# Modulated state-mixing layer followed by top-two routed experts with shared expert

A Trainium2 kernel in raw Bass, and a series of changes to it. Each change is traced through the code, then its result is given.

The kernel takes 2048 tokens as 16 tiles of 128, handled in 8 pairs. Each engine runs its own `body(it, lo, hi)` as a software pipeline: normalisation, state mixing, shared expert and routing of different pairs overlap, and semaphore counts alone order the engines. For each routed pair the sync engine reloads token rows into `hrow`, the vector engine writes row numbers into `idx4`, and the pool scatters the rows into `xs` with four indirect DMAs of 16 counts each. Later sections of `steps` run the expert products over `xs`, store results in `ys`, and gather them per token for the weighted sum.

## The inputs

The reference program's inputs, by name, type and shape:

~~~text
L0_attn_x: float32 [1, 2048, 512]
L0_attn_B: float32 [256, 512]
L0_attn_C: float32 [512, 256]
L0_attn_D: float32 [512]
L0_ffn_gate_w: float32 [8, 512]
L0_ffn_router_bias: float32 [8]
L0_ffn_W1: float32 [8, 512, 352]
L0_ffn_W3: float32 [8, 512, 352]
L0_ffn_W2: float32 [8, 352, 512]
L0_ffn_sw1: float32 [704, 512]
L0_ffn_sw3: float32 [704, 512]
L0_ffn_sw2: float32 [512, 704]
L0_c: float32 [1, 512]
L0_wmod: float32 [512, 3072]
~~~

## The kernel

This version passes the check below. Parts that the changes do not touch are left out, as marked.

~~~python
from contextlib import ExitStack
import concourse.bass as bass
from concourse import mybir
F32 = mybir.dt.float32
F32R = mybir.dt.float32r
BF16 = mybir.dt.bfloat16
I32 = mybir.dt.int32
U32 = mybir.dt.uint32
ALU = mybir.AluOpType
ACT = mybir.ActivationFunctionType
AX = mybir.AxisListType
P = 128
T, D, N, F, E = 2048, 512, 256, 352, 8
KD, KN = D // P, N // P
NT = T // P
NP = NT // 2
KF = -(-F // P)
FP = KF * P
UP = 2 * F
WSZ = KD * UP + KF * D
WDN = KD * UP
PIECES = [(0, WDN // 2), (WDN // 2, WDN), (WDN, WSZ)]
NW = len(PIECES)
SMAX = 2 * T // P + E
SMIN = 2 * T // P
R = T + P
KR, KM, KB = 12, 6, 9
UPA = UP + E
SH = KD * E
SHARED_A, SHARED_B = E + 1, E
CB = 2
NB = 2 * CB
EPS = 1e-5
BIG = 3.0e38
# ... lines 35 to 41 left out
CW = _at
TB_ROW, TB_OFF = 0, SMAX
TB_NEED = TB_OFF + SMAX + 1
TB_ORDER = TB_NEED + SMAX + 1
TB_FIN = TB_ORDER + E + 2
TB_ITERS = TB_FIN + E + 2
TB_JEND = TB_ITERS + 1
TB_PAR = TB_ITERS + 2
TBW = TB_PAR + E + 4
def build(nc, x, ccol, wmod, bt, ct, dvec, gwt, rb, w_all, consts, out):
    hs = nc.dram_tensor("hs_rows", (T, D), F32, kind="Internal").ap()
    xs = nc.dram_tensor("xs_rows", (E * R + P, D), F32, kind="Internal").ap()
    ys = nc.dram_tensor("ys_rows", (SMAX * P, D), F32, kind="Internal").ap()
    with ExitStack() as ctx:
        def sb(name, shape, dt=F32):
            return ctx.enter_context(nc.sbuf_tensor(name, shape, dt))
        def sem(name):
            return ctx.enter_context(nc.semaphore(name))
        bank = [ctx.enter_context(nc.psum_tensor(f"bank{i}", [P, 512], F32)) for i in range(8)]
        cst = sb("cst", [P, CW])
        def const(name):
            return cst[:, COL[name][0]:COL[name][1]]
        ident = const("ident")
        tri_b = sb("tri_b", [P, P], BF16)
# ... lines 66 to 190 left out
        s_shi = sem("s_shi")
        s_slo = sem("s_slo")
        s_xa, s_xb, s_xd = sem("s_xa"), sem("s_xb"), sem("s_xd")
        s_at = sem("s_at")
        s_x1 = sem("s_x1")
        s_u = sem("s_u")
        s_h2 = sem("s_h2")
        s_nat = sem("s_nat")
        s_h2T = sem("s_h2T")
        s_lg = sem("s_lg")
        s_gwh, s_gwl = sem("s_gwh"), sem("s_gwl")
        s_sc = sem("s_sc")
        s_rt = sem("s_rt")
        s_hrow = [sem("s_hrow"), sem("s_hrow_last")]
        s_w2g = sem("s_w2g")
        s_scat = sem("s_scat")
        s_rank = sem("s_rank")
        s_row, s_tab = sem("s_row"), sem("s_tab")
        s_pad = sem("s_pad")
        w_hi, w_raw, w_ready = [sem(f"w_hi{k}") for k in range(NW)], sem("w_raw"), sem("w_ready")
        q = {}
        for sec in "ASC":
            for n in ("xt", "xhi", "xlo", "up", "silu", "g", "gt", "ghi", "glo", "dn", "y", "idx"):
                q[sec, n] = sem(f"{n}_{sec}")
            q[sec, "xin"] = [sem(f"xin{j}_{sec}") for j in range(2)]
# ... lines 216 to 218 left out
        s_by, s_bx, s_bidx = sem("s_by"), sem("s_bx"), sem("s_bidx")
        s_brow = [sem(f"s_brow{t}") for t in range(NB)]
        s_b1, s_b2, s_b3, s_b4, s_bout = (sem(n) for n in ("s_b1", "s_b2", "s_b3", "s_b4", "s_bout"))
        block = ctx.enter_context(nc.Block())
        WM = [1, 0, 2, 4, 3, 5]
        SLOT, LOADED, MBANK = [0, 1, 2, 0, 1, 0], [16, 16, 16, 32, 32, 48], [0, 1, 0, 1, 7, 7]
# ... lines 225 to 232 left out
        def value(eng, v):
            if isinstance(v, int):
                return v
            at[0] += 1
            reg = eng.alloc_register(f"value{at[0]}")
            eng.reg_mov(reg, v)
            return reg
        def of_slot_a(w, w_a, k):
            a, b = PIECES[k]
            if k < NW - 1:
                h = KD // (NW - 1)
                return w_a[:, h * k:h * k + h, E:UPA], raw[:, a:b].rearrange("p (k c) -> p k c", c=UP)
            return w[:, SH + a:SH + b], raw[:, a:b]
        def pairs_of_b(eng):
            return eng.value_load(ti[0:1, TB_ITERS:TB_ITERS + 1], min_val=NP - 2, max_val=SMAX // 2 - 2) + 2
        def h2_bank(lo, j):
            return bank[(6, 4)[j]] if lo > NP else bank[4 + j]
        def live(lag, lo, hi):
            return lo - lag >= 0 and hi - lag < NP
        def routes(lo, hi):
            return lo - 4 >= 0 and hi - 4 < NP
        def steps(eng, step, known, unrolled=False):
            for i in range(CB):
                for j in range(2):
                    step(i, j, None, "B")
            iters = known()
            for i in range(CB, CB + 2):
                for j in range(2):
                    step(i, j, None, "S")
            with eng.Fori(CB + 2, iters + CB) as i:
                for j in range(2):
                    step(i, j, None, "S")
            first = NP - 1 if unrolled else CB + 2
            for c in range(CB, first):
                for j in range(2):
# ... lines 268 to 276 left out
        def _(sp):
# ... lines 278 to 283 left out
            def tiles(g):
                sp.dma_start(x_all[:, 4 * g:4 * g + 4, :], x_v[g]).then_inc(l_x[g], 16)
# ... lines 286 to 296 left out
            def shared(k):
                a, b = PIECES[k]
                sp.dma_start(raw[:, a:b], w_all[SHARED_A * P:(SHARED_A + 1) * P, a:b]).then_inc(l_w0[k], 16)
            shared(0)
            shared(1)
# ... lines 302 to 310 left out
                         zrow[:, :].unsqueeze(1).to_broadcast([P, SMAX - SMIN, D])).then_inc(s_pad, 16)
            sp.dma_start(xs[E * R:, :], zrow[:, :]).then_inc(s_pad, 16)
            sp.dma_start(xs[0:E * R, :].rearrange("(e r) d -> r e d", r=R)[0:P],
                         zrow[:, :].unsqueeze(1).to_broadcast([P, E, D])).then_inc(s_pad, 16)
            sp.wait_ge(s_mod, 6)
            for g in range(2, 4):
                tiles(g)
            def load(src, j, row):
                sp.dma_start(xin[:, j, :], src[bass.ds(row, P), :]).then_inc(q["S", "xin"][j], 16)
            def body(it, lo, hi):
                if lo == NP + 2:
                    sp.wait_ge(s_nat, NP * 16)
                    sp.wait_ge(s_h2T, NP)
                    for t in range(2):
                        load(hs, t, t * P)
                    sp.wait_ge(s_xd, NP)
                    sp.dma_start(hrow[1], hs[(NP - 1) * 2 * P:NP * 2 * P, :].rearrange("(b p) d -> p b d", p=P)
                                 ).then_inc(s_hrow[1], 16)
                if routes(lo, hi):
                    p = it - 4
                    left = value(sp, p * 64)
                    sp.wait_ge(s_nat, p * 16 + 16)
                    if lo > 4:
                        sp.wait_ge(s_scat, left)
                    sp.dma_start(hrow[0], hs[bass.ds(p * 2 * P, 2 * P), :].rearrange("(b p) d -> p b d", p=P)
                                 ).then_inc(s_hrow[0], 16)
                if live(2, lo, hi):
                    p = it - 2
                    sp.wait_ge(s_h2, p * 2 + 2)
                    sp.dma_start(hs[bass.ds(p * 2 * P, 2 * P), :].rearrange("(b p) d -> p b d", p=P),
                                 h2[:, :, :]).then_inc(s_nat, 16)
            sp.wait_ge(s_a12, 3)
            sp.wait_ge(s_colT, 1)
            iterations(sp, body)
            def next_b(s, j):
                row = row_of(s * 2 + (j + 3))
                sp.wait_ge(q["S", "xt"], s * 2 + (j + 2 + NB))
                load(xs, 1 - j, row)
            def next_c(s, j, tile):
                sp.wait_ge(q["S", "xt"], s * 2 + (j + 2 + NB))
                load(hs, 1 - j, tile * P)
            def row_of(n):
                return sp.value_load(ti[0:1, bass.ds(n + TB_ROW, 1)], min_val=0, max_val=E * R)
            def store_y(s, j):
                sp.wait_ge(q["S", "y"], s * 2 + (j + 1))
                sp.dma_start(ys[bass.ds(s * (2 * P) + j * P, P), :], ybuf[:, j, :]).then_inc(q["S", "ydma"][j], 16)
            def store_out(c, j):
                sp.wait_ge(s_c4, (c - CB) * 2 + (j + 1))
                sp.dma_start(out[bass.ds(c * (2 * P) + j * P, P), :], ybuf[:, j, :]).then_inc(q["C", "ydma"][j], 16)
            def store_first(t):
                sp.wait_ge(s_b4, t + 1)
                sp.dma_start(out[t * P:(t + 1) * P, :], rowb[t][:, 1, :]).then_inc(s_bout, 16)
            for t in range(2, NB):
                sp.wait_ge(q["S", "xt"], t - 1)
                load(hs, t % 2, t * P)
            sp.wait_ge(s_pad, 48)
            sp.wait_ge(s_scat, 64 * NP)
            sp.wait_ge(s_row, 1)
            for n in range(3):
                row = row_of(n)
                sp.wait_ge(q["S", "xt"], NB - 1 + n)
                load(xs, n % 2, row)
            sp.wait_ge(s_tab, 1)
            iters = pairs_of_b(sp)
            next_b(0, 0)
            next_b(0, 1)
# ... lines 377 to 401 left out
            for j in range(2):
                sp.wait_ge(q["C", "ydma"][j], 16 * (NP - CB))
            sp.wait_ge(s_bout, 16 * NB)
        @block.gpsimd
        def _(pool):
            pool.memset(eps_t[:, :], EPS).then_inc(pchain, 1)
            pool.memset(mhalf[:, :], -0.5).then_inc(pchain, 1)
            pool.memset(zrow[:, :], 0.0).then_inc(pchain, 1)
            pool.memset(mone[:, :], -1.0).then_inc(s_mone, 1)
            pool.wait_ge(pchain, 3)
            def fetch_raw(row):
                pool.dma_start(raw[:, :], w_all[bass.ds(row * P, P), :]).then_inc(w_raw, 16)
            def fetch(row, off, pieces=range(NW)):
                for k in pieces:
                    a, b = PIECES[k]
                    pool.dma_start(whi[:, bass.ds(off + (SH + a), b - a)], w_all[bass.ds(row * P, P), a:b],
                                   max_dma_last_dim=8192).then_inc(w_hi[k], 16)
            def load(n, row, off, used):
                fetch_raw(row)
                pool.wait_ge(q["S", "up"], used)
                fetch(row, off, (0, 1))
                pool.wait_ge(s_bidx, 1)
                low(n, off, (0, 1))
                pool.wait_ge(q["S", "dn"], used)
                fetch(row, off, (2,))
                low(n, off, (2,))
            def hi_part(k, slot_free):
                a, b = PIECES[k]
                slot_free()
                pool.dma_start(whi[:, SH + a:SH + b], w_all[0:P, a:b], max_dma_last_dim=8192).then_inc(w_hi[k], 16)
            def low(n, off, pieces=range(NW)):
                raw_there, hi_there = value(pool, n * 16), value(pool, n * 16)
                for k in pieces:
                    a, b = PIECES[k]
                    pool.wait_ge(pchain, 3)
                    if k == 0:
                        pool.wait_ge(w_raw, raw_there)
                    pool.wait_ge(w_hi[k], hi_there)
                    pool.tensor_tensor(wlo[:, bass.ds(off + (SH + a), b - a)], raw[:, a:b],
                                       whi[:, bass.ds(off + (SH + a), b - a)].bitcast(F32),
                                       ALU.subtract).then_inc(w_ready, 1)
            def times_d(p):
                pool.wait_ge(s_t, p * 2 + 2)
                pool.wait_ge(s_xd, p)
                for j in range(2):
                    pool.tensor_tensor(tmpa[:, j, :], tbuf[:, j, :], a12[:, 0, :], ALU.mult).then_inc(s_xa, 1)
            def with_d(p):
                pool.wait_ge(s_xa, p * 2 + 2)
                for j in range(2):
                    pool.tensor_tensor(tmpa[:, j, :], tmpa[:, j, :], a12[:, 1, :], ALU.add).then_inc(s_xb, 1)
                pool.wait_ge(s_xb, p * 2 + 2)
                xp = x_all[:, bass.ds(p * 2, 2), :]
                pool.tensor_tensor(xp, xp, tmpa[:, :, :], ALU.add).then_inc(s_xd, 1)
            def first_root(it, lo):
                pool.wait_ge(s_st1, it * 2 + 2)
                if lo > 0:
                    pool.wait_ge(s_mone, 1)
                    pool.tensor_tensor(neg1[:, :], mv1[:, :, 0], mone[:, :], ALU.mult).then_inc(s_neg1, 1)
                pool.tensor_tensor(ve1[:, :], mv1[:, :, 1], eps_t[:, :], ALU.add).then_inc(s_ve1, 1)
                pool.wait_ge(s_ve1, it + 1)
                if lo > 0:
                    pool.wait_ge(s_t, it * 2)
                pool.tensor_tensor(rs1[:, :], ve1[:, :], mhalf[:, :], ALU.pow).then_inc(s_rs1, 1)
                if lo > 0:
                    pool.wait_ge(s_neg1, it)
                    pool.wait_ge(s_rs1, it + 1)
                    pool.tensor_tensor(nm1[:, :], neg1[:, :], rs1[:, :], ALU.mult).then_inc(s_nm1, 1)
            def body(it, lo, hi):
                if lo == 2:
                    times_d(1)
                    first_root(it, lo)
                if live(2, lo, hi):
                    p = it - 2
                    pool.wait_ge(s_st2, p * 2 + 2)
                    pool.tensor_tensor(ve2[:, :], mv2[:, :, 1], eps_t[:, :], ALU.add).then_inc(s_ve2, 1)
                    pool.wait_ge(s_ve2, p + 1)
                    if lo > 2:
                        pool.wait_ge(s_h2, p * 2)
                    pool.tensor_tensor(rs2[:, :], ve2[:, :], mhalf[:, :], ALU.pow).then_inc(s_rs2, 1)
                if live(0, lo, hi) and lo != 2:
                    first_root(it, lo)
                if lo == 2:
                    with_d(1)
                if lo > 2 and live(0, lo, hi):
                    times_d(it)
                    with_d(it)
                if lo == hi == 3:
                    pool.wait_ge(w_ready, NW)
                    fetch_raw(SHARED_B)
                    fetch(SHARED_B, WSZ)
                if lo in (NP, NP + 1):
                    pool.wait_ge(s_h2, (lo - 2) * 2 + 2)
                    low(1, WSZ, [[0, 1], [2]][lo - NP])
                if lo == NP + 2:
                    pool.wait_ge(w_ready, 2 * NW)
                    for t in range(2):
                        pool.wait_ge(q["S", "xin"][t], 16)
                    fetch_raw(0)
                def scatter(p, last):
                    landed, known = 16 if last else value(pool, p * 16 + 16), value(pool, p * KR + KR)
                    pool.wait_ge(s_fold, 1)
                    pool.wait_ge(s_hrow[last], landed)
                    pool.wait_ge(s_rt, known)
                    for j in range(2):
                        for k in range(2):
                            pool.indirect_dma_start(
                                xs[:, :], bass.IndirectOffsetOnAxis(ap=idx4[last][:, 2 * j + k:2 * j + k + 1], axis=0),
                                hrow[last][:, j, :], None).then_inc(s_scat, 16)
                if lo == NP + 2:
                    hi_part(0, lambda: pool.wait_ge(q["A", "up"], NT))
                    hi_part(1, lambda: None)
                if routes(lo, hi):
                    scatter(it - 4, 0)
                if lo == NP + 2:
                    scatter(it - 3, 1)
                    hi_part(2, lambda: pool.wait_ge(q["A", "dn"], NT))
            body(0, 0, 0)
            pool.wait_ge(s_t, 2)
            pool.wait_ge(s_modc, 1)
            for j in range(2):
                pool.tensor_tensor(tmpa[:, j, :], tbuf[:, j, :], mods[:, 1, :], ALU.mult).then_inc(s_xa, 1)
            body(1, 1, 1)
            pool.wait_ge(s_xa, 2)
            pool.wait_ge(s_modc, 2)
            for j in range(2):
                pool.tensor_tensor(tmpa[:, j, :], tmpa[:, j, :], mods[:, 0, :], ALU.add).then_inc(s_xb, 1)
            pool.wait_ge(s_ga, 1)
            pool.wait_ge(l_attn, 32)
            pool.tensor_tensor(a12[:, 0, :], dbc, mods[:, 2, :], ALU.mult).then_inc(s_a12, 1)
            pool.wait_ge(s_a12, 1)
            pool.wait_ge(s_xb, 2)
            for j in range(2):
                pool.tensor_tensor(tmpa[:, j, :], tmpa[:, j, :], a12[:, 0, :], ALU.mult).then_inc(s_xu, 1)
            pool.wait_ge(s_xu, 2)
            pool.tensor_tensor(x_all[:, 0:2, :], x_all[:, 0:2, :], tmpa[:, :, :], ALU.add).then_inc(s_xd, 1)
            pool.tensor_tensor(a12[:, 1, :], a12[:, 0, :], mods[:, 0, :], ALU.mult).then_inc(s_a12, 1)
            pool.wait_ge(s_a12, 2)
            pool.tensor_tensor(a12[:, 0, :], a12[:, 0, :], mods[:, 1, :], ALU.mult).then_inc(s_a12, 1)
# ... lines 540 to 570 left out
            def gather(c, j):
                m = (c - CB) * 2 + j
                known, used = value(pool, m * 2 + 2), value(pool, m - 1)
                pool.wait_ge(s_tab, 1)
                pool.wait_ge(q["C", "idx"], known)
                if not (isinstance(c, int) and c == CB):
                    pool.wait_ge(s_c2, used)
                for k, dst in ((0, tbuf), (1, xtf)):
                    pool.indirect_dma_start(dst[:, j, :], None, ys[:, :],
                                            bass.IndirectOffsetOnAxis(ap=idx[j][k][:, :], axis=0)
                                            ).then_inc(s_gath[j], 16)
            def gather_first(t, k):
                pool.wait_ge(s_bidx, 1)
                pool.indirect_dma_start(rowb[t][:, k, :], None, ys[:, :],
                                        bass.IndirectOffsetOnAxis(ap=idxb[:, 2 * t + k:2 * t + k + 1], axis=0)
                                        ).then_inc(s_brow[t], 16)
            for j in range(2):
                gather(CB, j)
            for c in range(CB + 1, NP):
                for j in range(2):
                    gather(c, j)
                    n = (c - CB - 1) * 2 + j
                    if n < 2 * NB:
                        gather_first(n // 2, n % 2)
        @block.scalar
        def _(act):
            def high(i, j, src):
                act.wait_ge(q["S", "xt"], i * 2 + (j + 1))
                act.activation(xbh[:, j, :], src[:, :], ACT.Copy).then_inc(q["S", "xhi"], 1)
            def high_a(p, lo):
                act.wait_ge(s_h2T, p + 1)
                if lo > 3:
                    act.wait_ge(q["A", "up"], p * 2)
# ... lines 604 to 626 left out
            def first_weights(k):
                a, b = PIECES[k]
                act.wait_ge(l_w0[k], 16)
                if k == NW - 1:
                    act.wait_ge(s_w2g, 1)
                act.activation(*of_slot_a(whi, whi_a, k), ACT.Copy).then_inc(s_w0, 1)
            def turned(p, lo):
                act.wait_ge(s_tT, p + 1)
                if lo > 1:
                    act.wait_ge(s_stp, p)
                for j in range(2):
                    act.activation(thi[:, :, j * P:j * P + P],
                                   bank[2 + j][:, :].rearrange("p (k m) -> p k m", k=KD),
                                   ACT.Copy).then_inc(s_thi, 1)
            def normalise(it):
                act.wait_ge(s_nm1, it)
                act.wait_ge(s_tT, it)
                act.wait_ge(s_xa, it * 2)
                for j in range(2):
                    xt = x_all[:, bass.ds(it * 2 + j, 1), :].rearrange("p a d -> p (a d)")
                    act.activation(tbuf[:, j, :], xt, ACT.Identity, bias=nm1[:, j:j + 1],
                                   scale=rs1[:, j:j + 1]).then_inc(s_t, 1)
            def states(p, lo):
                act.wait_ge(s_stp, p + 1)
                if lo > 1:
                    act.wait_ge(s_slo, p)
                else:
                    act.wait_ge(s_fold, 1)
                for n in range(KN):
                    act.activation(st[:, n, :], bank[6][:, n * 2 * P:(n + 1) * 2 * P], ACT.Tanh,
                                   bias=bsa[:, n:n + 1]).then_inc(s_tanh, 1)
                act.wait_ge(s_tanh, p * 2 + 2)
                if lo > 1:
                    act.wait_ge(s_at, p)
                act.activation(shi[:, :, :], st[:, :, :], ACT.Copy).then_inc(s_shi, 1)
            def body(it, lo, hi):
                if live(1, lo, hi):
                    turned(it - 1, lo)
                if live(3, lo, hi):
                    p = it - 3
                    if lo < NP + 2:
                        high_a(p, lo)
                    if lo > NP:
                        scores(p - 1)
                    if lo == 3:
                        first_weights(2)
                    hidden(p, 0, lo)
                if live(1, lo, hi):
                    states(it - 1, lo)
                if live(0, lo, hi):
                    normalise(it)
                if live(3, lo, hi):
                    hidden(it - 3, 1, lo)
                    if lo < NP:
                        scores(it - 3)
            act.wait_ge(l_small, 32)
            act.activation(sil[:, :], c_in[:, :], ACT.Silu).then_inc(s_sil, 1)
            def modulation(i):
                m = WM[i]
                act.wait_ge(s_mod, i + 1)
                act.activation(mods[:, m, :], bank[MBANK[i]][:, :], ACT.Identity,
                               bias=const("ones")[:, 0:1] if m in (1, 4) else zrow[:, 0:1]).then_inc(s_modc, 1)
            act.wait_ge(pchain, 3)
            def magnitude(i):
                act.wait_ge(s_sign, 1 if i == 2 else 2)
                act.activation(mods[:, WM[i], :], bank[MBANK[i]][:, :], ACT.Abs, scale=2.0).then_inc(s_abs, 1)
            modulation(0)
# ... lines 694 to 696 left out
            magnitude(2)
            states(0, 1)
            act.wait_ge(s_cga, KN)
            act.activation(chi[:, :, :], cga[:, :, :], ACT.Copy).then_inc(s_chi, 1)
            modulation(3)
            first_weights(0)
            turned(1, 2)
            first_weights(1)
            modulation(4)
            normalise(2)
            states(1, 2)
            magnitude(5)
            act.wait_ge(l_gate, 32)
            act.activation(whi_a[:, :, 0:E], gw[:, :, :], ACT.Copy).then_inc(s_gwh, 1)
            iterations(act, body, 3)
            def result(i, j):
                act.wait_ge(q["S", "dn"], i * 2 + (j + 1))
                if isinstance(i, int) and i == CB:
                    act.wait_ge(s_scat, 64 * NP)
                else:
                    act.wait_ge(q["S", "ydma"][j], (i - CB) * 16)
                act.activation(ybuf[:, j, :], bank[5 + j][:, :], ACT.Copy).then_inc(q["S", "y"], 1)
            def step(i, j, c, sec):
                first, last = sec == "B" and i + j == 0, sec == "C" and isinstance(c, int) and c * 2 + j == NT - 1
                early = sec == "B" and i == 0
                def next_high():
                    if not first:
                        act.wait_ge(q["S", "up"], i * 2 + j)
                    high(i + j, 1 - j, bank[j])
                if not last and not early:
                    next_high()
                act.wait_ge(q["S", "up"], i * 2 + (j + 1))
# ... lines 729 to 748 left out
        def _(pe):
# ... lines 750 to 756 left out
            def modulation(i):
                pe.wait_ge(l_wm[SLOT[i]], LOADED[i])
                for k in range(KD):
                    mm = pe.matmul(bank[MBANK[i]][:, :], silb[k], ring[SLOT[i]][:, k, :],
                                   start=(k == 0), stop=(k == KD - 1))
                mm.then_inc(s_mod, 1)
# ... lines 763 to 776 left out
            def transposes(dst, src):
                for k in range(KD):
                    mm = pe.transpose(dst[:, k * P:(k + 1) * P], src[:, k * P:(k + 1) * P], ident)
                return mm
            def up(sec, i, j, off, there=None):
                xh, xl = (xah, xal) if sec == "A" else (xbh, xbl)
                pe.wait_ge(q[sec, "xlo"], i * 2 + (j + 1))
# ... lines 784 to 797 left out
                mm.then_inc(q[sec, "up"], 1)
            def down(sec, i, j, off, to, there=None):
                pe.wait_ge(q[sec, "glo"], i * 2 + (j + 1))
                if there:
# ... lines 802 to 818 left out
            def turn_t(p, lo):
# ... lines 820 to 827 left out
                mm.then_inc(s_tT, 1)
            def states(p, lo):
                pe.wait_ge(s_thi, p * 2 + 2)
                pe.wait_ge(s_tlo, p * 2 + 2)
                if lo > 1:
                    pe.wait_ge(s_tanh, p * 2)
                for n in range(KN):
                    t = slice(n * P, (n + 1) * P)
                    mm = product(bank[6][:, n * 2 * P:(n + 1) * 2 * P],
                                 [(bhi[:, k, t], blo[:, k, t], thi[:, k, :], tlo[:, k, :]) for k in range(KD)])
                mm.then_inc(s_stp, 1)
            def attention(p, lo):
                pe.wait_ge(s_slo, p + 1)
                if lo > 2:
                    pe.wait_ge(s_x1, p * 2)
# ... lines 843 to 861 left out
            def body(it, lo, hi):
# ... lines 863 to 895 left out
                if live(3, lo, hi):
                    pe.wait_ge(q["A", "xlo" if lo > NP else "xhi"], (it - 3) * 2 + 2)
                    pe.wait_ge(q["A", "g"], (it - 3) * 2 + 1)
                    turn_g(bank[4]).then_inc(q["A", "gt"], 1)
# ... lines 900 to 934 left out
            state_bias()
            pe.wait_ge(s_blo, 1)
            states(0, 1)
            pe.wait_ge(s_modc, 2)
# ... lines 939 to 959 left out
            def step(i, j, c, sec):
# ... lines 961 to 988 left out
                else:
                    if isinstance(i, int):
                        if CB * 2 >= i * 2 + j - 2 > 0:
                            pe.wait_ge(s_by, i * 2 + j - 2)
                        elif i * 2 + j - 2 > 0:
                            pe.wait_ge(q["S", "y"], i * 2 + j - 2 - NB)
                    elif c is None or isinstance(c, int) and (c - CB) * 2 + j <= 2:
                        pe.wait_ge(q["S", "y"], i * 2 + (j - 2 - NB))
                    else:
                        pe.wait_ge(q["C", "y"], c * 2 + (j - 2 - NB))
                    down("S", i - 1 + j, 1 - j, before, 5, 2 * NW if before is WSZ else need_dn[1 - j])
                if sec == "B" and i + j == CB:
# ... lines 1001 to 1011 left out
            iters = steps(pe, step, lambda: pairs_of_b(pe))
            pe.wait_ge(q["C", "y"], NT - 2 - NB)
            down("S", iters + (NP - 1), 1, pe.snap(off_b[1], min_val=0, max_val=WSZ), 5)
        @block.vector
        def _(dve):
# ... lines 1017 to 1026 left out
            for k in range(KD):
                dve.tensor_scalar(silb[k], const("ones"), sil[:, k:k + 1], None, ALU.mult).then_inc(s_silb, 1)
            def guard(i, sign, done):
                g, m = bank[MBANK[i]][:, :], mods[:, WM[i], :]
                dve.wait_ge(s_mod, i + 1)
                dve.tensor_scalar(sign, g, 0.0, 0.5, ALU.is_ge, ALU.subtract).then_inc(s_sign, 1)
                dve.wait_ge(s_sign, 1 if i == 2 else 2)
                dve.wait_ge(s_abs, 1 if i == 2 else 2)
                dve.scalar_tensor_tensor(m, m, 0.5, sign, ALU.max, ALU.mult).then_inc(done, 1)
            first8 = const("io")[:, 0:E]
# ... lines 1037 to 1049 left out
            def finish_a(p, j, lo):
                dve.wait_ge(q["A", "dn"], p * 2 + (j + 1))
                xt = x_all[:, bass.ds(p * 2 + j, 1), :].rearrange("p a d -> p (a d)")
                dve.tensor_tensor(xt, bank[j][:, :], xt, ALU.add).then_inc(q["A", "y"], 1)
            def route(p, lo, *which):
                pair = bass.ds(p * 2, 2)
                others = sel[:, :, :].unsqueeze(2).to_broadcast([P, 2, E, E])
                own = sel[:, :, :].unsqueeze(3).to_broadcast([P, 2, E, E])
                for n in which:
                    if n == 0:
                        dve.wait_ge(s_sc, p + 1)
                        ins = dve.tensor_tensor(sel[:, :, :], sc[:, pair, :],
                                                rbias[:, :].unsqueeze(1).to_broadcast([P, 2, E]), ALU.add)
                    else:
                        dve.wait_ge(s_rt, p * KR + n)
                    if n == 1:
                        ins = dve.tensor_tensor(ahead[:, :, :, E:2 * E], others, own, ALU.is_equal)
                    if n == 2:
                        ins = dve.tensor_tensor(ahead[:, :, :, 0:E], others, own, ALU.is_gt)
                    if n == 3:
                        ins = dve.tensor_tensor(ahead[:, :, :, E:2 * E], ahead[:, :, :, E:2 * E],
                                                lower[:, :, :].unsqueeze(1).to_broadcast([P, 2, E, E]), ALU.mult)
                    if n == 4:
                        ins = dve.tensor_reduce(rank[:, :, :], ahead[:, :, :, :], AX.X, ALU.add)
                    if n == 5:
                        ins = dve.tensor_scalar(mask[:, :, :], rank[:, :, :], 2.0, None, ALU.is_lt)
                    if n == 6:
                        ins = dve.tensor_tensor(oh[:, pair, :, :], rank[:, :, :].unsqueeze(2).to_broadcast([P, 2, 2, E]),
                                                which2, ALU.is_equal)
                    if n == 7:
                        dve.wait_ge(s_rank, p + 1)
                        ins = dve.tensor_tensor(rc[:, :, :], bank[7][:, 2 * E:4 * E].rearrange("p (t e) -> p t e", e=E),
                                                rbase[:, :].unsqueeze(1).to_broadcast([P, 2, E]), ALU.add)
                    if n == 8:
                        ins = dve.tensor_tensor(rbase[:, :], bank[7][:, 4 * E:5 * E], rbase[:, :], ALU.add)
                    if n == 9:
                        ins = dve.tensor_tensor(ra[:, :, :, :], rc[:, :, :].unsqueeze(2).to_broadcast([P, 2, 2, E]),
                                                oh[:, pair, :, :], ALU.mult)
                    if n == 10:
                        ins = dve.tensor_reduce(pos[:, pair, :], ra[:, :, :, :], AX.X, ALU.add)
                    if n == 11:
                        last = isinstance(p, int) and p == NP - 1
                        if lo > 4 and not last:
                            dve.wait_ge(s_scat, p * 64)
                        rows_of_pair = idx4[last][:, :].rearrange("p (t k) -> p t k", k=2)
                        with nc.allow_low_precision(reason="whole numbers under 2**24"):
                            ins = dve.tensor_reduce(rows_of_pair, ra[:, :, :, :], AX.X, ALU.add)
                    ins.then_inc(s_rt, 1)
            r0 = slice(0, 1)
            S, J = SMAX, E + 2
            one = const("ones")[r0, 0:E]
            tl0 = tl[r0, :]
            total, last_n = cum[r0, E - 1:E], ordn[:, E - 1:E]
            steps_c = const("steps")[r0, :]
            def over(v, n):
                return v[r0, :].unsqueeze(1).to_broadcast([1, n, E])
            def per(c, n):
                return c.unsqueeze(2).to_broadcast([1, n, E])
# ... lines 1108 to 1113 left out
            def table_rows():
# ... lines 1115 to 1136 left out
                dve.scalar_tensor_tensor(ti[:, TB_ROW:TB_ROW + S], steps_c, float(P), tr[:, :],
                                         ALU.mult, ALU.add).then_inc(s_row, 1)
            def table_rest():
                link(dve.tensor_scalar(tqi[:, :], tq[:, :], 0.0, None, ALU.add), False)
                link(dve.tensor_scalar(ti[:, TB_NEED:TB_NEED + S], tq[:, 0:S], float(NW), 2.0 * NW,
                                       ALU.mult, ALU.add), False)
                link(dve.tensor_scalar(ti[:, TB_NEED + S:TB_NEED + S + 1], last_n, float(NW), 2.0 * NW,
                                       ALU.mult, ALU.add), False)
                link(dve.tensor_scalar(ev[:, :], const("even")[r0, :], total, None, ALU.is_lt))
                link(dve.tensor_scalar(tqi[:, :], tqi[:, :], 1, None, ALU.bitwise_and), False)
                link(dve.tensor_reduce(tr[:, 0:1], ev[:, :], AX.X, ALU.add), False)
                link(dve.tensor_tensor(done, over(ordn, J), per(const("jseq")[r0, :], J), ALU.is_lt), False)
                link(dve.tensor_tensor(used, over(ordn, J), per(const("jseq0")[r0, :], J), ALU.is_le))
                link(dve.tensor_scalar(ti[:, TB_OFF:TB_OFF + S + 1], tqi[:, :], float(WSZ), None, ALU.mult), False)
                link(dve.tensor_scalar(ti[:, TB_ITERS:TB_ITERS + 1], tr[:, 0:1], -2.0, None, ALU.add), False)
                link(dve.tensor_scalar(ti[:, TB_JEND:TB_JEND + 1], last_n, 2.0, None, ALU.add), False)
                link(dve.tensor_tensor(used, used, over(tl, J), ALU.mult))
                link(dve.tensor_reduce(tr[:, 1:1 + J], done, AX.X, ALU.add), False)
                link(dve.tensor_reduce(tr[:, 1 + J:1 + 2 * J], used, AX.X, ALU.add))
                dve.tensor_copy(ti[:, TB_ORDER:TB_ORDER + J], tr[:, 1:1 + J])
                dve.tensor_scalar(ti[:, TB_FIN:TB_FIN + J], tr[:, 1 + J:1 + 2 * J], float(NB), None,
                                  ALU.add).then_inc(s_tab, 1)
            def first_weights(k):
                dve.wait_ge(s_w0, k + 1)
                (low_, raw_), (high_, _) = of_slot_a(wlo, wlo_a, k), of_slot_a(whi, whi_a, k)
                dve.tensor_tensor(low_, raw_, high_.bitcast(F32), ALU.subtract).then_inc(w_ready, 1)
            def turned_low(p, lo):
# ... lines 1164 to 1166 left out
                for j in range(2):
                    t = slice(j * P, (j + 1) * P)
                    dve.tensor_tensor(tlo[:, :, t], bank[2 + j][:, :].rearrange("p (k m) -> p k m", k=KD),
                                      thi[:, :, t].bitcast(F32), ALU.subtract).then_inc(s_tlo, 1)
            def normalise(it, lo, after=lambda j: None):
                dve.wait_ge(s_rs1, it + 1)
                if lo > 0:
# ... lines 1174 to 1180 left out
            def states_low(p):
                dve.wait_ge(s_shi, p + 1)
                dve.tensor_tensor(slo[:, :, :], st[:, :, :], shi[:, :, :].bitcast(F32),
                                  ALU.subtract).then_inc(s_slo, 1)
            def lows(i, j, src):
                dve.wait_ge(q["S", "xhi"], i * 2 + (j + 1))
# ... lines 1187 to 1313 left out
            for k in range(KD):
                dve.tensor_scalar(bhi[:, k, :], btr[:, k, :], cols[:, 1, k:k + 1], None, ALU.mult).then_inc(s_bhi, 1)
            turned_low(0, 1)
            dve.wait_ge(s_bhi, KD)
            for k in range(KD):
                ins = dve.scalar_tensor_tensor(blo[:, k, :], btr[:, k, :], cols[:, 1, k:k + 1],
                                               bhi[:, k, :].bitcast(F32), ALU.mult, ALU.subtract)
            ins.then_inc(s_blo, 1)
            guard(2, mods[:, 5, :], s_ga)
            dve.wait_ge(s_bsaT, 1)
            dve.tensor_copy(bsa[:, :], bank[5][:, 0:KN]).then_inc(s_fold, 1)
            dve.wait_ge(s_ga, 1)
            dve.wait_ge(l_attn, 32)
            for n in range(KN):
                dve.tensor_tensor(cga[:, n, :], cga[:, n, :], mods[:, 2, :], ALU.mult).then_inc(s_cga, 1)
            states_low(0)
            dve.wait_ge(s_chi, 1)
            dve.wait_ge(s_cga, KN)
            dve.tensor_tensor(clo[:, :, :], cga[:, :, :], chi[:, :, :].bitcast(F32), ALU.subtract).then_inc(s_foldc, 1)
            first_weights(0)
# ... lines 1334 to 1349 left out
            def routed():
# ... lines 1351 to 1369 left out
                dve.tensor_copy(idxb[:, :].rearrange("p (t k) -> p t k", k=2),
                                pos[:, 0:NB, :]).then_inc(s_bidx, 1)
            def offsets(c, j):
                if not (isinstance(c, int) and c == CB):
                    dve.wait_ge(s_gath[j], (c - CB) * 32)
                for k in range(2):
                    dve.tensor_copy(idx[j][k][:, :], pos[:, bass.ds(c * 2 + j, 1), k]).then_inc(q["C", "idx"], 1)
            def finish_b(t):
                y = bank[5 + t % 2][:, :]
# ... lines 1379 to 1382 left out
            def finish_first(t, half):
                y0, y1, w = rowb[t][:, 0, :], rowb[t][:, 1, :], [wts[:, t:t + 1, k] for k in range(2)]
                if half == 0:
                    dve.wait_ge(s_brow[t], 32)
                    dve.tensor_scalar(y0, y0, w[0], None, ALU.mult).then_inc(s_b1, 1)
                    dve.wait_ge(s_b1, t + 1)
                    dve.scalar_tensor_tensor(y1, y1, w[1], y0, ALU.mult, ALU.add).then_inc(s_b2, 1)
                else:
                    dve.wait_ge(s_b2, t + 1)
                    dve.tensor_tensor(y1, y1, mods[:, 5, :], ALU.mult).then_inc(s_b3, 1)
                    dve.wait_ge(s_b3, t + 1)
                    dve.tensor_tensor(y1, y1, x_all[:, t, :], ALU.add).then_inc(s_b4, 1)
# ... lines 1395 to 1413 left out
            def step(i, j, c, sec):
                first, last = sec == "B" and i + j == 0, sec == "C" and c * 2 + j == NT - 1
                early = sec == "B" and i == 0
                def next_lows():
                    if not first:
                        dve.wait_ge(q["S", "up"], i * 2 + j)
                    lows(i + j, 1 - j, bank[j])
                if not last and not early:
                    next_lows()
                if sec == "B" and i * 2 + j == 1:
                    dve.wait_ge(q["A", "y"], NT)
                    table_rows()
                s0 = sec == "S" and isinstance(i, int) and i + j == CB
                if s0:
                    routed()
                dve.wait_ge(q["S", "silu"], i * 2 + (j + 1))
                dve.wait_ge(q["S", "up"], i * 2 + (j + 1))
                if first:
                    dve.wait_ge(q["A", "gt"], NT)
                else:
                    dve.wait_ge(q["S", "gt"], i * 2 + j)
                if first:
                    route(NP - 1, NP + 3, *range(KM + 1, KR))
                dve.tensor_tensor(gbuf[:, 0:F], s1[:, :], bank[3][:, 0:F], ALU.mult).then_inc(q["S", "g"], 1)
                if sec == "B" and i * 2 + j == 1:
                    table_rest()
                m = (c - CB) * 2 + j - 3 if sec == "C" else -1
                if 0 <= m < 2 * NB:
                    finish_first(m // 2, m % 2)
                if early:
                    next_lows()
                if first:
                    finish_a(NP - 1, 1, NP + 3)
                dve.wait_ge(q["S", "ghi"], i * 2 + (j + 1))
                if first:
                    dve.wait_ge(q["A", "dn"], NT)
                else:
                    dve.wait_ge(q["S", "dn"], i * 2 + j)
                dve.tensor_tensor(gtl[:, :], bank[4][:, 0:FP], gth[:, :].bitcast(F32),
                                  ALU.subtract).then_inc(q["S", "glo"], 1)
                if sec == "B" and not first or s0:
                    finish_b(i * 2 + j - 1)
                if sec == "S" and isinstance(i, int) and i == CB + 1:
                    offsets(CB, j)
                if sec == "C" and c + j > CB:
# ... lines 1459 to 1467 left out
def kernel(L0_attn_x, L0_attn_B, L0_attn_C, L0_attn_D, L0_ffn_gate_w, L0_ffn_router_bias, L0_ffn_W1,
# ... lines 1469 to 1473 left out
    def chunks(a):
        return a.reshape(-1, P, a.shape[1]).transpose(1, 0, 2)
# ... lines 1476 to 1493 left out
    put("io", np.tile(np.arange(E), 2))
    put("io8", np.tile(np.arange(E) + E, 2))
# ... lines 1496 to 1516 left out
    args = [nc.dram_tensor(k, a.shape, mybir.dt.from_np(a.dtype), kind="ExternalInput").ap()
            for k, a in arrays.items()]
    res = nc.dram_tensor("out", (T, D), F32, kind="ExternalOutput").ap()
# ... lines 1520 to 1523 left out
~~~

## The check

Each version is built for the chip and then run in the instruction-level simulator with its race detector on. The run must end, and the outputs must be finite and agree with the reference within bounds. A version can fail by a data race (a PSUM bank conflict among them), a semaphore race, a deadlock, NaN or inf, wrong values, a read of memory that it has not written, or a refusal by the build. The simulator fills memory that was never written with NaN and refuses most reads of bytes that still belong to an earlier tile.

## Change 1, to the kernel above

~~~diff
--- before.py
+++ after.py
@@ -203,7 +203,7 @@
         s_rt = sem("s_rt")
         s_hrow = [sem("s_hrow"), sem("s_hrow_last")]
         s_w2g = sem("s_w2g")
-        s_scat = sem("s_scat")
+        s_scat, s_scat2 = sem("s_scat"), sem("s_scat2")
         s_rank = sem("s_rank")
         s_row, s_tab = sem("s_row"), sem("s_tab")
         s_pad = sem("s_pad")
@@ -317,6 +317,9 @@
                 tiles(g)
             def load(src, j, row):
                 sp.dma_start(xin[:, j, :], src[bass.ds(row, P), :]).then_inc(q["S", "xin"][j], 16)
+            def rows_of_pair(p, b):
+                sp.dma_start(hrow[b], hs[bass.ds(p * 2 * P, 2 * P), :].rearrange("(b p) d -> p b d", p=P)
+                             ).then_inc(s_hrow[b], 16)
             def body(it, lo, hi):
                 if lo == NP + 2:
                     sp.wait_ge(s_nat, NP * 16)
@@ -324,16 +327,16 @@
                     for t in range(2):
                         load(hs, t, t * P)
                     sp.wait_ge(s_xd, NP)
-                    sp.dma_start(hrow[1], hs[(NP - 1) * 2 * P:NP * 2 * P, :].rearrange("(b p) d -> p b d", p=P)
-                                 ).then_inc(s_hrow[1], 16)
-                if routes(lo, hi):
+                    rows_of_pair(NP - 2, 1)
+                    sp.wait_ge(s_scat, 64 * (NP - 2))
+                    rows_of_pair(NP - 1, 0)
+                elif routes(lo, hi):
                     p = it - 4
                     left = value(sp, p * 64)
                     sp.wait_ge(s_nat, p * 16 + 16)
                     if lo > 4:
                         sp.wait_ge(s_scat, left)
-                    sp.dma_start(hrow[0], hs[bass.ds(p * 2 * P, 2 * P), :].rearrange("(b p) d -> p b d", p=P)
-                                 ).then_inc(s_hrow[0], 16)
+                    rows_of_pair(p, 0)
                 if live(2, lo, hi):
                     p = it - 2
                     sp.wait_ge(s_h2, p * 2 + 2)
@@ -364,7 +367,8 @@
                 sp.wait_ge(q["S", "xt"], t - 1)
                 load(hs, t % 2, t * P)
             sp.wait_ge(s_pad, 48)
-            sp.wait_ge(s_scat, 64 * NP)
+            sp.wait_ge(s_scat, 64 * (NP - 1))
+            sp.wait_ge(s_scat2, 64)
             sp.wait_ge(s_row, 1)
             for n in range(3):
                 row = row_of(n)
@@ -499,6 +503,8 @@
                     fetch_raw(0)
                 def scatter(p, last):
                     landed, known = 16 if last else value(pool, p * 16 + 16), value(pool, p * KR + KR)
+                    if isinstance(p, int) and p == NP - 1:
+                        landed = 16 * (NP - 1)
                     pool.wait_ge(s_fold, 1)
                     pool.wait_ge(s_hrow[last], landed)
                     pool.wait_ge(s_rt, known)
@@ -506,14 +512,14 @@
                         for k in range(2):
                             pool.indirect_dma_start(
                                 xs[:, :], bass.IndirectOffsetOnAxis(ap=idx4[last][:, 2 * j + k:2 * j + k + 1], axis=0),
-                                hrow[last][:, j, :], None).then_inc(s_scat, 16)
+                                hrow[last][:, j, :], None).then_inc(s_scat2 if last else s_scat, 16)
                 if lo == NP + 2:
                     hi_part(0, lambda: pool.wait_ge(q["A", "up"], NT))
                     hi_part(1, lambda: None)
                 if routes(lo, hi):
-                    scatter(it - 4, 0)
+                    scatter(it - 4, lo == NP + 2)
                 if lo == NP + 2:
-                    scatter(it - 3, 1)
+                    scatter(it - 3, 0)
                     hi_part(2, lambda: pool.wait_ge(q["A", "dn"], NT))
             body(0, 0, 0)
             pool.wait_ge(s_t, 2)
@@ -590,8 +596,10 @@
                 for j in range(2):
                     gather(c, j)
                     n = (c - CB - 1) * 2 + j
-                    if n < 2 * NB:
-                        gather_first(n // 2, n % 2)
+                    if n == 0:
+                        gather_first(0, 0)
+                    if n + 1 < 2 * NB:
+                        gather_first((n + 1) // 2, (n + 1) % 2)
         @block.scalar
         def _(act):
             def high(i, j, src):
@@ -712,7 +720,8 @@
             def result(i, j):
                 act.wait_ge(q["S", "dn"], i * 2 + (j + 1))
                 if isinstance(i, int) and i == CB:
-                    act.wait_ge(s_scat, 64 * NP)
+                    act.wait_ge(s_scat, 64 * (NP - 1))
+                    act.wait_ge(s_scat2, 64)
                 else:
                     act.wait_ge(q["S", "ydma"][j], (i - CB) * 16)
                 act.activation(ybuf[:, j, :], bank[5 + j][:, :], ACT.Copy).then_inc(q["S", "y"], 1)
@@ -1088,8 +1097,10 @@
                     if n == 10:
                         ins = dve.tensor_reduce(pos[:, pair, :], ra[:, :, :, :], AX.X, ALU.add)
                     if n == 11:
-                        last = isinstance(p, int) and p == NP - 1
-                        if lo > 4 and not last:
+                        last = isinstance(p, int) and p == NP - 2
+                        if isinstance(p, int) and p == NP - 1:
+                            dve.wait_ge(s_scat, (NP - 2) * 64)
+                        elif lo > 4 and not last:
                             dve.wait_ge(s_scat, p * 64)
                         rows_of_pair = idx4[last][:, :].rearrange("p (t k) -> p t k", k=2)
                         with nc.allow_low_precision(reason="whole numbers under 2**24"):
@@ -1435,13 +1446,13 @@
                 if first:
                     route(NP - 1, NP + 3, *range(KM + 1, KR))
                 dve.tensor_tensor(gbuf[:, 0:F], s1[:, :], bank[3][:, 0:F], ALU.mult).then_inc(q["S", "g"], 1)
-                if sec == "B" and i * 2 + j == 1:
-                    table_rest()
                 m = (c - CB) * 2 + j - 3 if sec == "C" else -1
                 if 0 <= m < 2 * NB:
                     finish_first(m // 2, m % 2)
                 if early:
                     next_lows()
+                if sec == "B" and i * 2 + j == 1:
+                    table_rest()
                 if first:
                     finish_a(NP - 1, 1, NP + 3)
                 dve.wait_ge(q["S", "ghi"], i * 2 + (j + 1))
~~~

Pair NP - 2 moves to hrow[1], idx4[1] and a new s_scat2, pair NP - 1 moves to index 0, and gather_first and table_rest are issued at other points. Two things are to be checked: whether hrow[0] and idx4[0] are rewritten only after the scatters reading them have landed, and whether every wait on s_scat, s_scat2 and s_hrow names a count its increments reach.

`s_scat` now counts index-0 scatters only: pairs 0 to 5 give 6 × 64 = 384. The sync engine passes `sp.wait_ge(s_scat, 64 * (NP - 2))` = 384 before `rows_of_pair(NP - 1, 0)`, and `route` waits for the same 384 before writing pair 7 into `idx4[0]`. Pair 7's own increments cannot help meet either wait, because its scatter needs that load (`s_hrow[0]`) and that write (`s_rt` 96). So 384 means that all six scatters have landed. `hrow[1]` and `idx4[1]` are used once, for pair 6.

`s_hrow[0]` receives 6 × 16 + 16 = 112, which is `landed = 16 * (NP - 1)`. `s_hrow[1]` receives its 16. `s_scat` ends at 448 = 64 * (NP - 1), and `s_scat2` at 4 × 16 = 64, as the sync engine and `result` ask.

`gather_first` takes 0 and 1 at n = 0, then 2 to 7, so each `s_brow[t]` still gets 32. Each call moves at most one gather earlier, and in the printed lines nothing else uses `rowb` before it. `table_rest` follows `next_lows`, which needs tile 2; the sync engine loads that tile before it waits on `s_tab`.

Verdict: it passes the check.

Result: the version passed the check.

## Change 2, on top of change 1

This one passes the check and is taken as given; some later changes start from it.

~~~diff
--- before.py
+++ after.py
@@ -414,7 +414,7 @@
             pool.memset(mone[:, :], -1.0).then_inc(s_mone, 1)
             pool.wait_ge(pchain, 3)
             def fetch_raw(row):
-                pool.dma_start(raw[:, :], w_all[bass.ds(row * P, P), :]).then_inc(w_raw, 16)
+                pool.dma_start(raw[:, :], w_all[bass.ds(row * P, P), :], max_dma_last_dim=2176).then_inc(w_raw, 16)
             def fetch(row, off, pieces=range(NW)):
                 for k in pieces:
                     a, b = PIECES[k]
@@ -473,7 +473,6 @@
             def body(it, lo, hi):
                 if lo == 2:
                     times_d(1)
-                    first_root(it, lo)
                 if live(2, lo, hi):
                     p = it - 2
                     pool.wait_ge(s_st2, p * 2 + 2)
@@ -482,9 +481,10 @@
                     if lo > 2:
                         pool.wait_ge(s_h2, p * 2)
                     pool.tensor_tensor(rs2[:, :], ve2[:, :], mhalf[:, :], ALU.pow).then_inc(s_rs2, 1)
-                if live(0, lo, hi) and lo != 2:
+                if live(0, lo, hi):
                     first_root(it, lo)
                 if lo == 2:
+                    pool.wait_ge(s_slo, 2)
                     with_d(1)
                 if lo > 2 and live(0, lo, hi):
                     times_d(it)
@@ -527,12 +527,14 @@
             for j in range(2):
                 pool.tensor_tensor(tmpa[:, j, :], tbuf[:, j, :], mods[:, 1, :], ALU.mult).then_inc(s_xa, 1)
             body(1, 1, 1)
+            pool.wait_ge(s_blo, 1)
             pool.wait_ge(s_xa, 2)
             pool.wait_ge(s_modc, 2)
             for j in range(2):
                 pool.tensor_tensor(tmpa[:, j, :], tmpa[:, j, :], mods[:, 0, :], ALU.add).then_inc(s_xb, 1)
             pool.wait_ge(s_ga, 1)
             pool.wait_ge(l_attn, 32)
+            pool.wait_ge(s_cga, KN)
             pool.tensor_tensor(a12[:, 0, :], dbc, mods[:, 2, :], ALU.mult).then_inc(s_a12, 1)
             pool.wait_ge(s_a12, 1)
             pool.wait_ge(s_xb, 2)
@@ -711,8 +713,8 @@
             turned(1, 2)
             first_weights(1)
             modulation(4)
+            states(1, 2)
             normalise(2)
-            states(1, 2)
             magnitude(5)
             act.wait_ge(l_gate, 32)
             act.activation(whi_a[:, :, 0:E], gw[:, :, :], ACT.Copy).then_inc(s_gwh, 1)
~~~

## Change 3, to the kernel above

~~~diff
--- before.py
+++ after.py
@@ -478,9 +478,10 @@
                     if lo > 2:
                         pool.wait_ge(s_h2, p * 2)
                     pool.tensor_tensor(rs2[:, :], ve2[:, :], mhalf[:, :], ALU.pow).then_inc(s_rs2, 1)
-                if live(0, lo, hi) and lo != 2:
+                if live(0, lo, hi):
                     first_root(it, lo)
                 if lo == 2:
+                    pool.wait_ge(s_slo, 2)
                     with_d(1)
                 if lo > 2 and live(0, lo, hi):
                     times_d(it)
@@ -499,6 +500,8 @@
                     fetch_raw(0)
                 def scatter(p, last):
                     landed, known = 16 if last else value(pool, p * 16 + 16), value(pool, p * KR + KR)
+                    if isinstance(p, int) and p == NP - 1:
+                        landed = 16 * (NP - 1)
                     pool.wait_ge(s_fold, 1)
                     pool.wait_ge(s_hrow[last], landed)
                     pool.wait_ge(s_rt, known)
~~~

The later first_root call loses its lo != 2 condition while the earlier call stays, with_d(1) waits on s_slo, and scatter waits for 16 * (NP - 1) on pair NP - 1. Two things are to be checked: whether the increments of s_ve1, s_rs1 and s_nm1 match the counts their waiters name, and whether s_hrow[last] reaches landed for pair NP - 1.

Each `first_root` call adds one to `s_ve1`, and `pool.wait_ge(s_ve1, it + 1)` is written for one call per pair. After `body(0, 0, 0)` and `body(1, 1, 1)` the count is 2. At lo = 2 the early call brings it to 3, and the later call, no longer excluded, writes `ve1` again as the fourth add. Its wait names 3, already met, so its `ALU.pow` reads `ve1` with no wait on the add just before it. The Trainium skill's "GPSIMD Engine Reference" says consecutive Pool instructions are not a barrier between the Q7 cores. The race detector takes the read as unordered without a wait on that add: a data race on `ve1`.

The surplus also harms a chip. `act.wait_ge(s_nm1, it)` for pair 3 names 3, which pair 2's second call reaches, so pair 3 can be normalised with the old `nm1` and `rs1`.

For pair 7, `landed` becomes 16 × 7 = 112 with `last` = 1, while `s_hrow[1]` gets one DMA, 16. That wait can never pass, but it stands at lo = 10, long after the race at lo = 2.

Verdict: it fails with a data race.

Result: the version failed with a data race.

~~~text
RaceCondition: Single-core race (core 0)
READ(ve1) without proper synchronization with prior op WRITE(ve1) which is Pool instruction #35, but this READ is only synchronized with Pool instructions through #32.
Prior Instruction I-578 :  PL TensorTensor out=[dt.float32@ve1_set:[[2, 128], [1, 2]]] in=[dt.float32@mv1_set+1:[[4, 128], [2, 2]], dt.float32@eps_t_set:[[2, 128], [1, 2]]] op=AluOpType.add  update:S[s_ve1]++1
Current Instruction I-581 :  PL TensorTensor wait:S[s_t]>=4 out=[dt.float32@rs1_set:[[2, 128], [1, 2]]] in=[dt.float32@ve1_set:[[2, 128], [1, 2]], dt.float32@mhalf_set:[[2, 128], [1, 2]]] op=AluOpType.pow  update:S[s_rs1]++1
~~~

## Change 4, on top of change 2

~~~diff
--- before.py
+++ after.py
@@ -534,7 +534,6 @@
                 pool.tensor_tensor(tmpa[:, j, :], tmpa[:, j, :], mods[:, 0, :], ALU.add).then_inc(s_xb, 1)
             pool.wait_ge(s_ga, 1)
             pool.wait_ge(l_attn, 32)
-            pool.wait_ge(s_cga, KN)
             pool.tensor_tensor(a12[:, 0, :], dbc, mods[:, 2, :], ALU.mult).then_inc(s_a12, 1)
             pool.wait_ge(s_a12, 1)
             pool.wait_ge(s_xb, 2)
@@ -598,10 +597,8 @@
                 for j in range(2):
                     gather(c, j)
                     n = (c - CB - 1) * 2 + j
-                    if n == 0:
-                        gather_first(0, 0)
-                    if n + 1 < 2 * NB:
-                        gather_first((n + 1) // 2, (n + 1) % 2)
+                    if n < 2 * NB:
+                        gather_first(n // 2, n % 2)
         @block.scalar
         def _(act):
             def high(i, j, src):
~~~

The pool drops its wait on s_cga before the first a12 product, and gather_first returns to one call per gather, at n. Two things are to be checked: whether s_ga and l_attn alone order that product after the writers of dbc and mods[:, 2, :], and whether each rowb half is gathered exactly once and raises s_brow[t] to 32 for finish_first.

`mods[:, 2, :]` is last written by `guard(2, mods[:, 5, :], s_ga)`, since `WM[2]` is 2, and that write raises `s_ga`. `pool.wait_ge(s_ga, 1)` therefore orders the product behind it, and `pool.wait_ge(l_attn, 32)` stays for the loaded operand. Between guard's increment and the last `s_cga` increment the vector engine runs three instructions: the copy into `bsa` and two products into `cga[:, n, :]`. They read `bank[5]`, `cga` and `mods[:, 2, :]`. The pool's next lines write `a12`, `tmpa` and `x_all`, so among these printed instructions the dropped wait ordered no conflicting pair, and the first kernel passes without it; two reads of `mods[:, 2, :]` may overlap.

In the gather loop c runs from 3 to 7, so n = (c - CB - 1) * 2 + j runs from 0 to 9. `if n < 2 * NB:` admits 0 to 7, and (n // 2, n % 2) names each of four `rowb[t]` with both halves exactly once. Each call adds 16, so every `s_brow[t]` reaches 32, the count in `dve.wait_ge(s_brow[t], 32)`. The only wait inside `gather_first`, on `s_bidx`, is unchanged, and the loop is again that of the first kernel, which passes.

Verdict: it passes the check.

Result: the version passed the check.

## Change 5, on top of change 2

~~~diff
--- before.py
+++ after.py
@@ -414,7 +414,7 @@
             pool.memset(mone[:, :], -1.0).then_inc(s_mone, 1)
             pool.wait_ge(pchain, 3)
             def fetch_raw(row):
-                pool.dma_start(raw[:, :], w_all[bass.ds(row * P, P), :], max_dma_last_dim=2176).then_inc(w_raw, 16)
+                pool.dma_start(raw[:, :], w_all[bass.ds(row * P, P), :]).then_inc(w_raw, 16)
             def fetch(row, off, pieces=range(NW)):
                 for k in pieces:
                     a, b = PIECES[k]
@@ -527,14 +527,12 @@
             for j in range(2):
                 pool.tensor_tensor(tmpa[:, j, :], tbuf[:, j, :], mods[:, 1, :], ALU.mult).then_inc(s_xa, 1)
             body(1, 1, 1)
-            pool.wait_ge(s_blo, 1)
             pool.wait_ge(s_xa, 2)
             pool.wait_ge(s_modc, 2)
             for j in range(2):
                 pool.tensor_tensor(tmpa[:, j, :], tmpa[:, j, :], mods[:, 0, :], ALU.add).then_inc(s_xb, 1)
             pool.wait_ge(s_ga, 1)
             pool.wait_ge(l_attn, 32)
-            pool.wait_ge(s_cga, KN)
             pool.tensor_tensor(a12[:, 0, :], dbc, mods[:, 2, :], ALU.mult).then_inc(s_a12, 1)
             pool.wait_ge(s_a12, 1)
             pool.wait_ge(s_xb, 2)
~~~

The DMA in fetch_raw loses max_dma_last_dim=2176, and the pool loses its waits on s_blo and s_cga before the first a12 products. Two things are to be checked: whether the remaining waits order the pool's accesses to tmpa, mods, dbc and a12 against the other engines, and whether fetch_raw still fills raw and raises w_raw as low expects.

`s_blo` comes from the vector engine's writes to `blo`, which read `btr`, `cols` and `bhi`. `guard(2, mods[:, 5, :], s_ga)` stands after them in that strict FIFO, so `pool.wait_ge(s_ga, 1)` still places the `a12` products behind them. Only the two adds of `mods[:, 0, :]` into `tmpa` gain freedom. They keep `s_xa` at 2 and `s_modc` at 2, and guard touches `mods[:, 2, :]` and `mods[:, 5, :]`.

`s_cga` covered, beyond `s_ga`, the copy into `bsa` and two products into `cga`. In the printed lines these share only reads of `mods[:, 2, :]` with the pool, and the first kernel passes with neither wait. `l_attn` at 32 remains for `dbc`, and `s_a12` and `s_xb` order the pool's own `a12` and `tmpa` steps.

`fetch_raw` names the same 128 rows of 4352 floats and carries one `.then_inc(w_raw, 16)` however the rows are cut. `fetch_raw(SHARED_B)` waits for `w_ready` at 3 and `fetch_raw(0)` for 6, so `raw` has been read before each. `low(1, WSZ, ...)` waits for `w_raw` at 16, the first fetch's whole count.

Verdict: it passes the check.

Result: the version passed the check.
